# A change to a kernel

A Trainium2 kernel in raw Bass. Each change is traced through the code before it is run; then its result is given, and at the end why.

## The inputs

From the reference program:

~~~python
kernel_name = 'mk_gnn_preln_d4_gnn_r8_1a58f6'
~~~

The reference program's inputs, by name, type and shape:

~~~text
x: float32 [1250, 512]
src: int32 [40000]
dst: int32 [40000]
edge_attr_20: float32 [40000, 20]
edge_attr_4: float32 [40000, 4]
edge_type_32: int32 [40000]
edge_weight: float32 [40000]
edge_weight1: float32 [40000, 1]
L0_gnn_bases: float32 [8, 512, 512]
L0_gnn_w_comp: float32 [32, 8]
L0_gnn_h_bias: float32 [512]
L1_gnn_W1: float32 [512, 512]
L1_gnn_b1: float32 [512]
L1_gnn_W2: float32 [512, 512]
L1_gnn_b2: float32 [512]
L2_gnn_w_in2f_s: float32 [128, 32]
L2_gnn_w_in2f_v: float32 [128, 32]
L2_gnn_W1: float32 [20, 32]
L2_gnn_b1: float32 [32]
L2_gnn_W2: float32 [32, 192]
L2_gnn_b2: float32 [192]
L2_gnn_w_f2o1_s: float32 [64, 128]
L2_gnn_w_f2o1_v: float32 [64, 128]
L2_gnn_w_f2o2_s: float32 [128, 128]
L2_gnn_w_f2o2_v: float32 [128, 128]
L3_gnn_label: int32 [1]
L3_gnn_W1_l: float32 [512, 512]
L3_gnn_W1_r: float32 [512, 512]
L3_gnn_b1: float32 [512]
L3_gnn_W2_l: float32 [512, 512]
L3_gnn_W2_r: float32 [512, 512]
L3_gnn_b2: float32 [512]
~~~

## The kernel

This version passes the check below. Parts that the changes do not touch are left out, as marked.

~~~python
import concourse.bass as bass
from concourse import mybir
from contextlib import ExitStack
P = 128
NODES, FEAT, EDGES = 1250, 512, 40000
BLOCKS = -(-NODES // P)
LAST = NODES - (BLOCKS - 1) * P
HALF = BLOCKS // 2
KIN = FEAT // P
CHUNKS = 320
REAL_CHUNKS = -(-EDGES // P)
TAIL = EDGES - (REAL_CHUNKS - 1) * P
# ... lines 13 to 17 left out
HOTW = max(P, AWIN)
# ... lines 19 to 21 left out
RING = 8
QUAD = 4
PAIRS = 3
LAPS = REAL_CHUNKS // (4 * RING)
ATTS = 4
STEPS = 81
PLACES = STEPS * QUAD
RADIALS = -(-STEPS // QUAD)
# ... lines 30 to 34 left out
RAD, HID = 20, 32
MSG = 256
# ... lines 37 to 42 left out
GROUPS = [(0, 3 * P), (3 * P, 6 * P), (6 * P, NODES)]
TURNED = KIN * len(GROUPS)
UPPER_FIRST = [9, 5, 6, 7, 8, 0, 1, 2, 3, 4]
ADJ_ORDER = [9, 0, 5, 1, 6, 2, 7, 3, 8, 4]
# ... lines 47 to 52 stand in the diff
PACK = 1 << 16
OFFSET = 1 << 24
assert EDGES // P + BLOCKS <= PLACES
assert (EDGES - (SELF * BLOCKS - 1) * P) // P + BLOCKS <= STEPS * (QUAD - 1) and SELF * BLOCKS <= STEPS
def rows(n):
    return P if n < BLOCKS - 1 else LAST
# ... lines 59 to 61 left out
    def up(self):
        self.n = self.n + 1
        return 1
def graph_layers(nc, src, dst, dst_next, etype, norm, attr, x, bases, w_comp, h_bias, g_w1, g_b1, g_w2, g_b2,
# ... lines 66 to 69 left out
    i32, u16 = mybir.dt.int32, mybir.dt.uint16
    ALU, ACT = mybir.AluOpType, mybir.ActivationFunctionType
    h_rows = nc.dram_tensor("h_rows", (NODES, FEAT), f32).ap()
# ... lines 73 to 78 stand in the diff
            return scope.enter_context(nc.sbuf_tensor(name, shape, dt))
        def sem(name):
            return ctx.enter_context(nc.semaphore(name))
        ident = sb(ctx, "ident", [P, P], f32)
        ones = sb(ctx, "ones", [P, P], f32)
        below = sb(ctx, "below", [P, P], bf16)
        ones_b = sb(ctx, "ones_b", [P, P], bf16)
        iota_a = sb(ctx, "iota_a", [P, HOTW], f16)
        src_i = sb(ctx, "src_i", [P, CHUNKS], i32)
        dst_i = sb(ctx, "dst_i", [P, CHUNKS], i32)
# ... lines 89 to 97 left out
        stat6 = sb(ctx, "stat6", [P, BLOCKS, 6], f32)
        mv = sb(ctx, "mv", [P, BLOCKS, 2], f32)
        std = sb(ctx, "std", [P, BLOCKS], f32)
        rstd = sb(ctx, "rstd", [P, BLOCKS], f32)
        nmr = sb(ctx, "nmr", [P, BLOCKS], f32)
# ... lines 103 to 105 left out
        epsb = sb(ctx, "epsb", [P, 1], f32)
        iota_w = sb(ctx, "iota_w", [P, 16], f32)
# ... lines 108 to 113 stand in the diff
        x_in = zk[KIN - 1][:, 0:BLOCKS * FEAT].rearrange("p (n f) -> p n f", f=FEAT)
        coef_scope = ExitStack()
        coef = sb(coef_scope, "coef", [P, CHUNKS, BASES], f32)
        offs = sb(coef_scope, "offs", [P, CHUNKS], f16)
        part = ExitStack()
        gath = sb(part, "gath", [P, RING, FEAT], f32)
        idx = sb(part, "idx", [P, 2, 2 * RING], i32)
        hit = sb(part, "hit", [P, 2, QUAD, WIN], f32)
        shared = ExitStack()
        et_i = sb(shared, "et_i", [QUAD * SLICES, ETS * P], i32)
        shared.close()
        shared = ExitStack()
        et_1 = sb(shared, "et_1", [P, 2, ETS * P], bf16)
        shared.close()
        shared = ExitStack()
# ... lines 129 to 135 left out
        wc_part = sb(part, "wc_part", [P, 3, QUAD * BASES], bf16)
        rel_id = sb(part, "rel_id", [P, 1], f32)
# ... lines 138 to 149 stand in the diff
        cnt = sb(part, "cnt", [P, BLOCKS, DSTP], u16)
        xt = sb(part, "xt", [P, 2, FEAT], f32)
# ... lines 152 to 170 left out
        late = ExitStack()
        shared = ExitStack()
# ... lines 173 to 175 left out
        xs = sb(late, "xs", [P, BLOCKS, FEAT], f32)
        shared = ExitStack()
# ... lines 178 to 181 left out
        shared = ExitStack()
# ... lines 183 to 207 stand in the diff
        at = sb(late, "at", [P, 2, QUAD, QUAD, ROW], f32)
        agg = sb(late, "agg", [P, BLOCKS * MSG], f32)
        flat = sb(late, "flat", [P, 14 * P], f32)
        low = sb(late, "low", [P, 2, FEAT], f32)
        src_of = sb(late, "src_of", [P, 2, QUAD * QUAD, 1], i32)
        at_t = sb(late, "at_t", [P, QUAD * P], f32)
        iota_h = sb(late, "iota_h", [P, P], f32)
        w1_blk = sb(late, "w1_blk", [P, P], f32)
        w2_blk = sb(late, "w2_blk", [P, QUAD * P], f32)
        b1_c = sb(late, "b1_c", [P, 1], f32)
        b2_f = sb(late, "b2_f", [3, 2, P], f32)
        b2_r = sb(late, "b2_r", [P, P], bf16)
# ... lines 220 to 228 stand in the diff
        agg_t = flat[:, 4 * P:8 * P].rearrange("p (a j n) -> p a j n", a=2, j=2)
        ssp = flat[:, 8 * P:14 * P].rearrange("p (a j n) -> p a j n", a=2, j=3)
        sv_t = at[:, :, :, :, :].rearrange("p a s c w -> p a s (c w)")
        u_out = agg[:, BLOCKS * P:2 * BLOCKS * P].rearrange("p (n f) -> p n f", f=P)
        w1_t = [xt[:, 0, :], xt[:, 1, :], z[:, 3, 4, 0:FEAT], z[:, 3, 5, 0:FEAT]]
        ps_all = ctx.enter_context(nc.psum_tensor("ps", [P, 8, 512], f32))
        ps = [ps_all[:, i, :] for i in range(8)]
        acc = ps_all[:, 3:8, :].rearrange("p i n -> p (i n)")
        def semaphores(names):
# ... lines 238 to 243 stand in the diff
        ld_base = semaphores("ld_base0 ld_base1 ld_base2 ld_base3")
        ld_xl, ld_xz, ld_xh, st_x = semaphores("ld_xl ld_xz ld_xh st_x")
        ld_att, st_att = semaphores("ld_att0 ld_att1 ld_att2 ld_att3"), semaphores("st_att0 st_att1 st_att2 st_att3")
        ld_at = semaphores("ld_at0 ld_at1")
        st_o = semaphores("st_o0 st_o1")
        gathered = [sem(f"gathered{i}") for i in range(RING)]
        u_in = [sem(f"u_in{i}") for i in range(RING)]
        const, zero_ok, cnt_in, hit_ok, g_o, ga_o, z_zero, z_zero_a, et_hot, win_out, win_pe, cnt_pe, coef_pe, coef_ok, fit_ok = semaphores(
            "const zero_ok cnt_in hit_ok g_o ga_o z_zero z_zero_a et_hot win_out win_pe cnt_pe coef_pe coef_ok fit_ok")
        src_ok, hot_abs, hot_src = semaphores("src_ok hot_abs hot_src")
        ln_stat, ln_std, ln_rs, ln_h = semaphores("ln_stat ln_std ln_rs ln_h")
        idx_ok, spread_ok, z_pe, z_add = semaphores("idx_ok spread_ok z_pe z_add")
        edges_done = sem("edges_done")
        in_ok, rank_pe, rank_ok, cnt_zero = semaphores("in_ok rank_pe rank_ok cnt_zero")
# ... lines 258 to 261 left out
        adj_act, adj_ok, deg_pe, deg_ok, deg_sq, dis_ok, bias_ok, low_ok = semaphores(
            "adj_act adj_ok deg_pe deg_ok deg_sq dis_ok bias_ok low_ok")
        h_row, tr_pe, ht_ok, lin_pe, hi_ok, agg_pe, pr_pe, out_ok = semaphores(
            "h_row tr_pe ht_ok lin_pe hi_ok agg_pe pr_pe out_ok")
        u_pe, u_ev, t_pe, t_act, h_pe, h_act, h_ok, w_pe, y_ok, p_ok, v_ok, m_ok, m_pe, agg_ok, pre_ok = semaphores(
            "u_pe u_ev t_pe t_act h_pe h_act h_ok w_pe y_ok p_ok v_ok m_ok m_pe agg_ok pre_ok")
        q_t, q_ev, q_o, q_act, q_ok, q_pe, q_x = semaphores("q_t q_ev q_o q_act q_ok q_pe q_x")
        dve_o, act_o = semaphores("dve_o act_o")
        at_free, near_pe, near_ev, node_pe, node_ok = semaphores("at_free near_pe near_ev node_pe node_ok")
        ld_w1, ld_mu, ld_w3, ld_next, split_ok = semaphores("ld_w1 ld_mu ld_w3 ld_next split_ok")
        TURN = (5, 4)
        HT = [0, BLOCKS, BLOCKS + TURNED, 2 * BLOCKS + TURNED, 3 * BLOCKS + TURNED, 3 * BLOCKS + 2 * TURNED]
        AGG = [0, TURNED, TURNED + BLOCKS, 2 * TURNED + BLOCKS, 2 * TURNED + 2 * BLOCKS]
        def ht_of(q):
            return q if q < BLOCKS else q + TURNED
        OCT = 2 * QUAD
# ... lines 278 to 299 left out
        LOW_OCT, LOW_APART = counted(tile_end(LOWER + 6)) // OCT + 1, 5
# ... lines 301 to 303 left out
        ATT_DONE = [16 * len([t for t in range(REAL_CHUNKS) if t // QUAD % ATTS == slot]) for slot in range(ATTS)]
        def steps(eng, n, first, last, body, skip=0):
            for i in range(skip, first):
                body(i)
            with eng.Fori(first, n - last) as i:
                body(i)
            for i in range(n - last, n):
# ... lines 311 to 320 stand in the diff
            for st in range(STEPS // 8 * 8, STEPS):
                body(st, st // QUAD, st % 2, st % 8)
# ... lines 323 to 332 left out
        def after(eng, s, value):
            if not isinstance(value, int) or value > 0:
                eng.wait_ge(s, value)
        block = ctx.enter_context(nc.Block())
        @block.sync
        def _(sp):
# ... lines 339 to 372 left out
            for g in range(REAL_QUADS // ATTS * ATTS, REAL_QUADS):
                attributes(g, g % ATTS, g // ATTS)
# ... lines 375 to 387 stand in the diff
                    sp.wait_ge(t_pe, qn - 1)
                    sp.wait_ge(y_ok, qn - 1)
                sp.dma_start(at[:, par, :, :, :].rearrange("p s c w -> p (s c w)"),
                             slots[bass.ds(qn * QUAD * QUAD * P, QUAD * QUAD * P), :].rearrange(
# ... lines 392 to 397 stand in the diff
                sp.dma_start(ov_t[2 * HID * i:2 * HID * (i + 1), :], m_ov).then_inc(ld_mq, 16)
# ... lines 399 to 413 stand in the diff
            sp.dma_start(wb[:, :, :], s_w2r.rearrange("(k p) f -> p k f", p=P)).then_inc(ld_mq, 16)
            for n in range(BLOCKS):
                sp.wait_ge(out_ok, AGG[3] + n + 1)
                sp.dma_start(out[n * P:n * P + rows(n), :], low[0:rows(n), n % 2, :]).then_inc(st_o[n % 2], 16)
# ... lines 418 to 420 left out
        def _(act):
            def normed_rows(k, i, n, src_t, to):
                r = rows(n)
                act.wait_ge(ln_rs, BLOCKS * k + i + 1)
                return nc.scalar.activation(to, src_t[0:r, n, :], ACT.Relu, bias=nmr[0:r, n:n + 1], scale=rstd[0:r, n:n + 1])
            def std_of(k, i, n):
                r = rows(n)
                act.wait_ge(ln_stat, BLOCKS * k + i + 1)
                nc.scalar.activation(std[0:r, n:n + 1], mv[0:r, n, 1:2], ACT.Sqrt, bias=epsb[0:r, :]).then_inc(ln_std, 1)
            def row_slot(q, n):
                after(act, tr_pe, q - RING_H + 1)
                return hr[0:rows(n), q % RING_H, :]
            def evacuate_transposed(q, n):
                r = rows(n)
                act.wait_ge(tr_pe, q + 1)
                nc.scalar.activation(ht[:, :, n * P:n * P + r],
                                     ps[TURN[q % 2]][:, :].rearrange("p (k c) -> p k c", k=KIN)[:, :, 0:r], ACT.Copy)\
                    .then_inc(ht_ok, 1)
# ... lines 439 to 536 left out
            for i in range(BLOCKS + 4):
# ... lines 538 to 550 left out
                if i >= 4:
# ... lines 552 to 557 left out
                    if i == 4:
                        act.dma_start(b_a[:, 0:KIN], g_b1).then_inc(ld_w12, 16)
                        act.dma_start(b_b[:, :], g_b2.to_broadcast([P, FEAT])).then_inc(ld_w12, 16)
            act.dma_start(wa[:, :, :], g_w2.rearrange("(k p) f -> p k f", p=P)).then_inc(ld_w12, 16)
# ... lines 562 to 586 stand in the diff
                    nc.scalar.activation(at_t[:, :], ps[2][:, :], ACT.Abs, bias=row_neg[:, :]).then_inc(act_o, 1)
                    act.wait_ge(act_o, 3 * (r + 1) + 3)
                    nc.scalar.activation(hot_u[:, :], at_t[:, :], ACT.Relu, bias=1.0, scale=-1.0).then_inc(near_ev, 1)
                if more(r + 1) and s8 % QUAD == 3:
# ... lines 591 to 597 stand in the diff
                    act.wait_ge(w_pe, st + 2)
                    act.wait_ge(y_ok, rn + 1)
                    after(act, m_ok, st)
                    for c in range(QUAD):
                        q = (s8 + 1) % QUAD * QUAD + c
                        last = nc.scalar.activation(py[:, 1 - par, c, :], ps[1 - par][:, c * P:c * P + 2 * HID],
                                                    ACT.Copy, scale=yr[:, rpar, q, 0:1])
                    last.then_inc(p_ok, 1)
                if more(r + 1) and s8 % QUAD == 0:
                    act.wait_ge(t_pe, r + 2)
                    after(act, h_pe, r + 1)
                    nc.scalar.activation(at_t[:, :], ps[2][:, :], ACT.Copy).then_inc(t_act, 1)
                if more(r + 1) and s8 % QUAD == 1:
                    act.wait_ge(h_pe, r + 2)
                    after(act, h_ok, r + 1)
                    nc.scalar.activation(soft[:, 1, :], ps[2][:, :], ACT.Relu, bias=b1_c[:, :])
                    nc.scalar.activation(soft[:, 0, :], ps[2][:, :], ACT.Abs, bias=b1_c[:, :]).then_inc(act_o, 1)
                    act.wait_ge(act_o, 3 * (r + 1) + 1)
# ... lines 616 to 623 stand in the diff
                nc.scalar.activation(agg[:, i * 512:(i + 1) * 512], ps[3 + i], ACT.Copy).then_inc(agg_ok, 1)
# ... lines 625 to 675 left out
        def _(pool):
            nc.gpsimd.iota(pid_i[:, 0:1], pattern=[[0, 1]], base=0, channel_multiplier=1)
            nc.gpsimd.iota(pid[:, :], pattern=[[0, 1]], base=0, channel_multiplier=1,
                           allow_small_or_imprecise_dtypes=True)
            nc.gpsimd.iota(col_id, pattern=[[1, P]], base=0, channel_multiplier=0,
                           allow_small_or_imprecise_dtypes=True)
            nc.gpsimd.iota(iota_a[:, :], pattern=[[1, HOTW]], base=0, channel_multiplier=0,
                           allow_small_or_imprecise_dtypes=True)
            nc.gpsimd.iota(iota_w[:, :], pattern=[[1, 16]], base=0, channel_multiplier=0,
                           allow_small_or_imprecise_dtypes=True)
            nc.gpsimd.memset(ones[:, :], 1.0)
# ... lines 687 to 692 stand in the diff
            pool.wait_ge(cnt_in, 2)
# ... lines 694 to 715 left out
            def rest_of_program(skip):
# ... lines 717 to 720 left out
                def scatter_lap(i, turn_of, chunks=2 * OCT):
# ... lines 722 to 724 left out
                    for c in range(chunks):
# ... lines 726 to 732 left out
                        nc.gpsimd.indirect_dma_start(
                            out=slots, out_offset=bass.IndirectOffsetOnAxis(
                                ap=idx_s[0:r, turn_of, c:c + 1], axis=0),
                            in_=att_of[slot][0:r, c % QUAD, :], in_offset=None).then_inc(st_att[slot], 16)
                laps = REAL_CHUNKS // (2 * OCT)
                copy_slots(0, 0)
                with pool.Fori(0, laps // 2) as i:
                    for turn_of in range(2):
# ... lines 741 to 761 stand in the diff
                        last = (s8 - 2) % RING
                        pool.wait_ge(u_in[last], in_reg(pool, lap_u(st - 2, last, QUAD - skip)))
                        pool.sem_inc(at_free, 1)
# ... lines 765 to 771 stand in the diff
                    gather_dst(st, st % 2, st % 8)
# ... lines 773 to 801 left out
        def _(pe):
# ... lines 803 to 817 left out
            for i in range(2 * SLICES):
# ... lines 819 to 825 stand in the diff
                for g in range(half * ETS // 2, (half + 1) * ETS // 2):
# ... lines 827 to 891 left out
            def layers(upper, lower, graph, near):
                def transpose_rows(q, n, vectors=False):
                    r = rows(n)
                    pe.wait_ge(h_row, q + 1)
                    after(pe, ht_ok, ht_of(q) - 1)
                    bank, h = ps[TURN[q % 2]], hr[0:r, q % RING_H, :]
                    for k in range(KIN):
                        part = h[:, k - 1 + P:FEAT:3] if vectors and k else h[:, k * P:(k + 1) * P]
                        last = nc.tensor.transpose(bank[:, k * P:k * P + r], part, ident[0:r, 0:r])
                    last.then_inc(tr_pe, 1)
# ... lines 902 to 908 left out
                def aggregate(lap, n, bank, order=range(BLOCKS)):
                    r = rows(n)
                    for i, s in enumerate(order):
                        if n == 0:
                            if lap == 0:
                                pe.wait_ge(adj_ok, i + 1)
                            pe.wait_ge(split_ok, lap * BLOCKS + (UPPER_FIRST.index(s) if lap == 0 else i) + 1)
                        for part in (upper, lower):
                            last = mm(bank[0:r, :], graph[0:rows(s), s, n * P:n * P + r], part[0:rows(s), s, :],
                                      start=(i == 0 and part is upper), stop=(i == BLOCKS - 1 and part is lower))
                    last.then_inc(agg_pe, 1)
# ... lines 920 to 963 left out
                def u_product(n):
                    r = rows(n)
                    pe.wait_ge(ht_ok, HT[2] + n + 1)
                    if n == 0:
                        pe.wait_ge(split_ok, 2 * BLOCKS)
                    after(pe, u_ev, n - 1)
                    for j in range(4):
# ... lines 971 to 986 stand in the diff
                        skip_runtime_bounds_check_because="counted on the chip")[1]
                def message(st, r, par, s8):
# ... lines 989 to 1025 left out
                    if valid(st):
# ... lines 1027 to 1029 left out
                        else:
                            place = load_places(seg_i[0:1, bass.ds(st * QUAD, QUAD)])
                        pe.wait_ge(m_ok, st + 1)
# ... lines 1033 to 1046 stand in the diff
                pe.wait_ge(ld_mq, 16 * 5)
                pe.wait_ge(agg_ok, HALF)
# ... lines 1049 to 1157 left out
        def _(dve):
# ... lines 1159 to 1223 left out
            v.tensor_reduce(inside[:, :], tmp_b, mybir.AxisListType.X, ALU.add).then_inc(cnt_in, 1)
            v.scalar_tensor_tensor(tmp_a, tmp_a, float(BLOCKS), tmp_i, ALU.mult, ALU.add)\
                .then_inc(dve_o, n_v.up())
# ... lines 1227 to 1233 stand in the diff
                dve.wait_ge(wc_up, 1)
                v.tensor_tensor(wc_blk[:, :], wc_blk[:, :], wc_part[:, 0, :], ALU.subtract).then_inc(wc_low, 1)
            def split_rest():
                dve.wait_ge(wc_low, 1)
                dve.wait_ge(wc_up, 2)
                v.tensor_tensor(wc_part[:, 2, :], wc_blk[:, :], wc_part[:, 1, :], ALU.subtract).then_inc(wc_ok, 1)
# ... lines 1240 to 1255 left out
            def beside(i):
                if i == 1:
# ... lines 1258 to 1263 stand in the diff
                    coefficients(i - 3)
# ... lines 1265 to 1273 left out
            v.tensor_reduce(near_n[:, 0:BLOCKS], near_hot, mybir.AxisListType.X, ALU.add).then_inc(dve_o, n_v.up())
# ... lines 1275 to 1277 left out
            for i in range(BLOCKS, 2 * SLICES + 2):
# ... lines 1279 to 1285 stand in the diff
                    dve.wait_ge(dve_o, n_v.n)
# ... lines 1287 to 1487 left out
            def sum_blocks():
# ... lines 1489 to 1495 left out
                for i, (a, b) in enumerate(((0, HALF * P), (HALF * P, NODES))):
                    last = v.tensor_tensor(deg_part[i], cnt_sum[:, 0, a:b], cnt_sum[:, 4, a:b], ALU.add)
                last.then_inc(cnt_done, 1)
            shared_waits = n_v.n
            def layers(graph, near):
# ... lines 1501 to 1509 left out
                def scaled(n):
                    return dis[0:rows(n), n:n + 1]
# ... lines 1512 to 1541 left out
                for s in range(HALF):
# ... lines 1543 to 1545 left out
                    if not near:
                        v.tensor_copy(graph[:, above, :], cnt[:, above, 0:NODES]).then_inc(dve_o, n_v.up())
                        dve.wait_ge(dve_o, n_v.n)
                    diag = graph[0:r, above, above * P:above * P + r]
                    v.tensor_tensor(diag, diag.bitcast(f32), ident[0:r, 0:r], ALU.add).then_inc(adj_ok, 1)
                    v.tensor_copy(graph[:, s, :], cnt[:, s, 0:NODES]).then_inc(dve_o, n_v.up())
                    lower_part(HALF + s, UPPER_FIRST[HALF + s], scaled(UPPER_FIRST[HALF + s]))
# ... lines 1553 to 1558 stand in the diff
                        r = rows(n)
                        last = v.tensor_tensor(xs[0:r, n, :], xs[0:r, n, :], b_b[0:r, :], ALU.add)
# ... lines 1561 to 1590 left out
                v.tensor_scalar(seg_i[:, :], seg_g, float(MSG), None, ALU.mult).then_inc(dve_o, n_v.up())
                lower_part(2 * BLOCKS - 1, BLOCKS - 1, scaled(BLOCKS - 1))
                def second(n):
                    r = rows(n)
                    dve.wait_ge(agg_pe, AGG[1] + n + 1)
# ... lines 1596 to 1650 stand in the diff
                    y = yr[:, rpar, q:q + QUAD, 1:4].unsqueeze(3).broadcast_to([P, QUAD, 3, HID])
# ... lines 1652 to 1674 left out
                def message(st, r, par, s8):
                    rpar = (s8 // QUAD + 1) % 2
                    if more(r + 1) and s8 % QUAD == 3:
                        dve.wait_ge(h_act, r + 2)
                        after(dve, w_pe, st - QUAD + 1)
                        v.scalar_tensor_tensor(hid[:, rpar, :], soft[:, 0, :], -LOG2, soft[:, 1, :],
                                               ALU.add, ALU.add).then_inc(h_ok, 1)
                    if valid(st):
                        messages(st, r, par, s8)
                    if more(r + 1) and s8 % QUAD == 0:
                        dve.wait_ge(ld_at[rpar], loaded(r + 1, rpar))
                        after(dve, near_pe, 2 * (r + 1) - 1)
                        v.tensor_copy(dst_b[:, :, :], at[:, rpar, :, 0, DSTC:DSTC + 1].bitcast(i32))
                        if not isinstance(r, int) or r >= 1:
                            dve.wait_ge(m_ok, st)
                            dve.wait_ge(p_ok, st)
                        v.tensor_scalar(src_of[:, rpar, :, :], slot_words(rpar, SRCC, SRCC + 1).bitcast(i32), P - 1, None,
                                        ALU.bitwise_and)
# ... lines 1693 to 1698 stand in the diff
                    v.tensor_copy(agg[:, i * 512:(i + 1) * 512], ps[3 + i]).then_inc(agg_ok, 1)
                dve.wait_ge(ld_mq, 16 * 5)
                v.tensor_scalar(os_t[HID:2 * HID, :], os_t[HID:2 * HID, :], IS3, None, ALU.mult).then_inc(q_x, 1)
# ... lines 1702 to 1820 left out
        m_w2=np.asarray(L2_gnn_W2).reshape(HID, HID, 6)[:, :, order].transpose(0, 2, 1).reshape(HID, 4 * HID),
        m_b2=np.asarray(L2_gnn_b2).reshape(HID, 6)[:, order].T.reshape(1, 4 * HID),
# ... lines 1823 to 1835 left out
~~~

## The check

Each version is built for the chip and then run in the instruction-level simulator with its race detector on. The run must end, and the outputs must be finite and agree with the reference within bounds. A version can fail by a data race, a semaphore race, a deadlock, NaN or inf, wrong values, a read of memory that it has not written, or a refusal by the build. The simulator fills memory that was never written with NaN and refuses most reads of bytes that still belong to an earlier tile.

## Change 1, to the kernel above

~~~diff
--- before.py
+++ after.py
@@ -47,6 +47,7 @@
 ETS = 8
 SLICES = CHUNKS // QUAD // ETS
 NEAR_CHUNKS, SELF = 94, 8
+SOON, SOON_BLOCKS, SOON_CHUNKS = 4, 5, 215
 DONE_BY = [106, 148, 180, 207, 231]
 JOINS = [0, 20, 26, 52, 52, 84, 84, 84, 84, 84]
 BANKS = [4, 5, 6, 3, 4, 0, 1, 2, 3, 4]
@@ -73,6 +74,7 @@
     x1_rows = nc.dram_tensor("x1_rows", (HALF * P, FEAT), f32).ap()
     slots = nc.dram_tensor("slots", (SLOTS, ROW), f32).ap()
     u_rows = nc.dram_tensor("u_rows", (NODES, P), f32).ap()
+    u_soon = nc.dram_tensor("u_soon", (SOON_BLOCKS * P, P), f32).ap()
     ctx = ExitStack()
     with ctx:
         def sb(scope, name, shape, dt):
@@ -108,6 +110,7 @@
         sized_i = sb(ctx, "sized_i", [P, 2], i32)
         one_off = sb(ctx, "one_off", [P, 2], f32)
         turn = sb(ctx, "turn", [P, 2], f32)
+        row_neg = sb(ctx, "row_neg", [P, 1], f32)
         z_scope = ExitStack()
         z = sb(z_scope, "z", [P, KIN, BASES, DSTP], f32)
         zk = [z[:, k, :, :].rearrange("p b d -> p (b d)") for k in range(KIN)]
@@ -138,12 +141,13 @@
         pid = sb(part, "pid", [P, 1], f32)
         pid_i = sb(part, "pid_i", [P, 2], i32)
         inside = sb(part, "inside", [P, 1], f32)
-        near_n = sb(part, "near_n", [P, BLOCKS + 1 + HALF], f32)
-        near_b = sb(part, "near_b", [1, BLOCKS + 2 + HALF], f32)
+        near_n = sb(part, "near_n", [P, BLOCKS + 3 + HALF], f32)
+        near_b = sb(part, "near_b", [1, BLOCKS + 4 + HALF], f32)
         part.close()
         tmp_a, tmp_b, tmp_i = gath[:, 7, 0:CHUNKS], gath[:, 6, 0:CHUNKS], gath[:, 5, 0:CHUNKS].bitcast(i32)
         win_f, col_id = gath[0:1, 4, 0:CHUNKS], gath[:, 3, 0:P]
         near_hot = gath[:, 0, :].bitcast(bf16)[:, 0:BLOCKS * NEAR_CHUNKS].rearrange("p (s t) -> p s t", s=BLOCKS)
+        soon_hot = gath[:, 1, :].bitcast(bf16)[:, 0:SOON_CHUNKS]
         next_i, rising = gath[:, 2, 0:CHUNKS].bitcast(i32), gath[:, 1, 0:CHUNKS]
         coef_scope.close()
         part = ExitStack()
@@ -183,25 +187,25 @@
         hl = sb(shared, "hl", [P, BLOCKS, FEAT], f32r)
         hr = sb(shared, "hr", [P, RING_H, FEAT], f32)
         shared.close()
-        hot_u = sb(late, "hot_u", [P, QUAD * P], bf16)
-        u_near = sb(late, "u_near", [P, 3, P], bf16)
-        u_left = sb(late, "u_left", [P, 320], f32)
+        sb(late, "spare_0", [P, 768], f32)
         py = sb(late, "py", [P, 2, QUAD, 2 * HID], f32)
         vy = sb(late, "vy", [P, QUAD, 3, HID], f32)
         v_sum = sb(late, "v_sum", [P, QUAD, HID], f32)
         sw = sb(late, "sw", [P, QUAD, HID], f32)
-        yr = sb(late, "yr", [P, 2, QUAD * QUAD, 4], f32)
+        sb(late, "spare_1", [P, P], f32)
         msg = sb(late, "msg", [P, 2, QUAD, MSG], f32)
         hot = sb(late, "hot", [P, 2, QUAD, P], f32)
-        soft = sb(late, "soft", [P, 2, QUAD * P], f32)
-        hid = sb(late, "hid", [P, 2, QUAD * P], f32)
+        sb(late, "spare_2", [P, 4 * QUAD * P], f32)
+        shared = ExitStack()
+        u_first = sb(shared, "u_first", [P, RING, QUAD + 1, P], f32)
+        shared.close()
         wa = sb(late, "wa", [P, KIN, FEAT], f32)
-        seg_i = sb(late, "seg_i", [1, PLACES], i32)
         wb = sb(late, "wb", [P, KIN, FEAT], f32)
         b_a = sb(late, "b_a", [P, FEAT], f32)
         b_b = sb(late, "b_b", [P, FEAT], f32)
         ws_t = sb(late, "ws_t", [P, HID], f32)
         wv_t = sb(late, "wv_t", [P, HID], f32)
+        sb(late, "spare_3", [P, PLACES], f32)
         shared = ExitStack()
         ht2 = sb(shared, "ht2", [P, KIN, NODES], f32)
         shared.close()
@@ -220,9 +224,15 @@
         b2_p = sb(late, "b2_p", [3, 3, P], bf16)
         ident_b = sb(late, "ident_b", [P, P], bf16)
         dst_b = sb(late, "dst_b", [P, QUAD, 1], bf16)
-        row_neg = sb(late, "row_neg", [P, 1], f32)
         seg_k = sb(late, "seg_k", [1, BLOCKS], f32)
+        hid = sb(late, "hid", [P, 2, QUAD * P], f32)
+        hot_u = sb(late, "hot_u", [P, QUAD * P], bf16)
+        u_near = sb(late, "u_near", [P, 3, P], bf16)
+        yr = sb(late, "yr", [P, 2, QUAD * QUAD, 4], f32)
+        u_left = sb(late, "u_left", [P, P], f32)
         late.close()
+        soft = low
+        seg_i = flat[0:1, QUAD * P:QUAD * P + PLACES].bitcast(i32)
         by_node = hr[:, :, :].rearrange("p s f -> p (s f)")[:, 0:NODES]
         seg_f, seg_g = (t[0:1, 0:PLACES] for t in (at_t, flat))
         os_t, ov_t, qs_t, qv_t = (flat[:, P * i:P * (i + 1)] for i in range(4))
@@ -238,6 +248,7 @@
             return [sem(n) for n in names.split()]
         ld_tab, ld_wc, ld_bias, st_h, st_zero, ld_w12, st_u, ld_mp, ld_mq, ld_x1 = semaphores(
             "ld_tab ld_wc ld_bias st_h st_zero ld_w12 st_u ld_mp ld_mq ld_x1")
+        st_soon = sem("st_soon")
         ld_x = semaphores("ld_xp0 ld_xp1 ld_xp2 ld_xp3 ld_xp4")
         ld_et, ld_norm, row_ok, sel_ok, et_ok, et_pe, wc_ok, wc_up, wc_low = semaphores(
             "ld_et ld_norm row_ok sel_ok et_ok et_pe wc_ok wc_up wc_low")
@@ -311,10 +322,13 @@
                 body(i)
         def valid(st):
             return not isinstance(st, int) or 0 <= st < STEPS
-        FIRST_BODY = (-QUAD, -1, 0, QUAD)
-        def message_steps(eng, body, first=-QUAD):
-            for st in range(first, 8):
-                body(st, st // QUAD, st % 2, st % 8)
+        def at_step(st):
+            return st, st // QUAD, st % 2, st % 8
+        def u_ring(st):
+            return u_first if isinstance(st, int) and st < RING else u
+        def message_steps(eng, body):
+            for st in range(8):
+                body(*at_step(st))
             with eng.Fori(1, STEPS // 8) as i:
                 for s8 in range(8):
                     body(i * 8 + s8, i * 2 + s8 // QUAD, s8 % 2, s8)
@@ -375,13 +389,6 @@
             sp.wait_ge(adj_ok, BLOCKS)
             for slot in range(ATTS):
                 sp.wait_ge(st_att[slot], ATT_DONE[slot])
-            sp.wait_ge(cnt_zero, 2)
-            for c in range(QUAD):
-                h = slice(HID * c, HID * (c + 1))
-                sp.dma_start(w1_blk[HID * c:HID * c + RAD, h], m_w1).then_inc(ld_mp, 16)
-                sp.dma_start(w2_blk[h, P * c:P * (c + 1)], m_w2).then_inc(ld_mp, 16)
-                sp.dma_start(b1_c[h, :], m_b1).then_inc(ld_mp, 16)
-            sp.dma_start(b2_f[:, 0, :], m_b2.to_broadcast([3, P])).then_inc(ld_mp, 16)
             def sorted_quad(qn, par):
                 if not isinstance(qn, int) or qn >= 2:
                     sp.wait_ge(at_free, qn - 1)
@@ -392,6 +399,11 @@
                                  "(p t) w -> p (t w)", p=P)).then_inc(ld_at[par], 16)
             for qn in range(2):
                 sorted_quad(qn, qn)
+            def sorted_pair(i):
+                for par in range(2):
+                    sorted_quad(2 * i + par, par)
+            steps(sp, RADIALS // 2, 1, 0, sorted_pair, skip=1)
+            sorted_quad(RADIALS - 1, 0)
             sp.wait_ge(u_ev, BLOCKS)
             sp.dma_start(os_t[0:2 * HID, :], m_os).then_inc(ld_mq, 16)
             for i in range(2):
@@ -399,15 +411,11 @@
             sp.dma_start(qs_t, m_qs).then_inc(ld_mq, 16)
             sp.dma_start(qv_t, m_qv).then_inc(ld_mq, 16)
             sp.wait_ge(out_ok, AGG[2])
+            sp.wait_ge(m_ok, RING)
             for t, w in ((wa, s_w1l), (wb, s_w1r)):
                 sp.dma_start(t[:, :, :], w.rearrange("(k p) f -> p k f", p=P)).then_inc(ld_w3, 16)
             sp.dma_start(b_a[:, 0:KIN], s_b1).then_inc(ld_w3, 16)
             sp.dma_start(b_b[:, :], s_b2.to_broadcast([P, FEAT])).then_inc(ld_w3, 16)
-            def sorted_pair(i):
-                for par in range(2):
-                    sorted_quad(2 * i + par, par)
-            steps(sp, RADIALS // 2, 1, 0, sorted_pair, skip=1)
-            sorted_quad(RADIALS - 1, 0)
             sp.wait_ge(lin_pe, 3 * BLOCKS)
             sp.dma_start(wa[:, :, :], s_w2l.rearrange("(k p) f -> p k f", p=P)).then_inc(ld_w3, 16)
             sp.wait_ge(pr_pe, TURNED)
@@ -562,25 +570,18 @@
             act.wait_ge(adj_ok, BLOCKS)
             act.dma_start(ws_t[:, :], m_ws).then_inc(ld_mu, 16)
             act.dma_start(wv_t[:, :], m_wv).then_inc(ld_mu, 16)
+            act.wait_ge(cnt_zero, 2)
+            for c in range(QUAD):
+                h = slice(HID * c, HID * (c + 1))
+                act.dma_start(w1_blk[HID * c:HID * c + RAD, h], m_w1).then_inc(ld_mp, 16)
+                act.dma_start(w2_blk[h, P * c:P * (c + 1)], m_w2).then_inc(ld_mp, 16)
+                act.dma_start(b1_c[h, :], m_b1).then_inc(ld_mp, 16)
+            act.dma_start(b2_f[:, 0, :], m_b2.to_broadcast([3, P])).then_inc(ld_mp, 16)
+            nc.scalar.preload_act_table_set("natural_log_exp_and_others")
             act.wait_ge(ld_w12, 48)
             turned(0, ht, ACT.Relu)
             for n in range(BLOCKS):
                 upper_part(BLOCKS + n, n, dis[0:rows(n), n:n + 1])
-            scale_b = P ** -0.5
-            for n in range(BLOCKS + 2):
-                if n < BLOCKS:
-                    std_of(2, n, n)
-                    normed_rows(2, n, n, xs, row_slot(BLOCKS + n, n)).then_inc(h_row, 1)
-                if 1 <= n < BLOCKS + 1:
-                    evacuate_transposed(BLOCKS + n - 1, n - 1)
-                if n >= 2:
-                    m = n - 2
-                    r = rows(m)
-                    act.wait_ge(u_pe, m + 1)
-                    nc.scalar.activation(u_out[0:r, m, :], ps[6 + m % 2][0:r, 0:P], ACT.Copy, scale=scale_b)\
-                        .then_inc(u_ev, 1)
-                    act.wait_ge(u_ev, m + 1)
-                    act.dma_start(u_rows[m * P:m * P + r, :], u_out[0:r, m, :]).then_inc(st_u, 16)
             def radial(st, r, par, s8):
                 if more(r + 1) and s8 % QUAD == 2:
                     act.wait_ge(near_pe, 2 * (r + 1) + 1)
@@ -591,7 +592,7 @@
                     half = (s8 // QUAD + 1) % 2 * QUAD
                     act.wait_ge(near_pe, 2 * (r + 1) + 2)
                     after(act, m_ok, st - 3)
-                    nc.scalar.activation(u[:, half:half + QUAD, 0, :], ps[2].rearrange("p (s f) -> p s f", f=P), ACT.Copy)\
+                    nc.scalar.activation(u_ring(st + 1)[:, half:half + QUAD, 0, :], ps[2].rearrange("p (s f) -> p s f", f=P), ACT.Copy)\
                         .then_inc(near_ev, 1)
                 if valid(st + 1):
                     rn, rpar = (r + (s8 + 1) // QUAD - s8 // QUAD, (s8 + 1) // QUAD % 2)
@@ -616,8 +617,35 @@
                     nc.scalar.activation(soft[:, 0, :], soft[:, 0, :], ACT.Exp, scale=-1.0).then_inc(act_o, 1)
                     act.wait_ge(act_o, 3 * (r + 1) + 2)
                     nc.scalar.activation(soft[:, 0, :], soft[:, 0, :], ACT.Ln, bias=1.0).then_inc(h_act, 1)
-            nc.scalar.preload_act_table_set("natural_log_exp_and_others")
-            act.wait_ge(ld_mp, 16 * 13)
+            scale_b = P ** -0.5
+            for n in range(BLOCKS + 2):
+                if n < BLOCKS:
+                    r = rows(n)
+                    act.wait_ge(ln_stat, 2 * BLOCKS + n + 1)
+                    nc.scalar.activation(std[0:r, n:n + 1], mv[0:r, n, 1:2], ACT.Ln, bias=epsb[0:r, :]).then_inc(deg_sq, 1)
+                    act.wait_ge(deg_sq, n + 2)
+                    nc.scalar.activation(rstd[0:r, n:n + 1], std[0:r, n:n + 1], ACT.Exp, scale=-0.5).then_inc(ln_std, 1)
+                    normed_rows(2, n, n, xs, row_slot(BLOCKS + n, n)).then_inc(h_row, 1)
+                if 1 <= n < BLOCKS + 1:
+                    evacuate_transposed(BLOCKS + n - 1, n - 1)
+                if n >= 2:
+                    m = n - 2
+                    r = rows(m)
+                    act.wait_ge(u_pe, m + 1)
+                    nc.scalar.activation(u_out[0:r, m, :], ps[6 + m % 2][0:r, 0:P], ACT.Copy, scale=scale_b)\
+                        .then_inc(u_ev, 1)
+                    act.wait_ge(u_ev, m + 1)
+                    act.dma_start(u_rows[m * P:m * P + r, :], u_out[0:r, m, :]).then_inc(st_u, 16)
+                    if m < SOON_BLOCKS:
+                        act.dma_start(u_soon[m * P:m * P + r, :], u_out[0:r, m, :]).then_inc(st_soon, 16)
+                if n == 6:
+                    radial(*at_step(-4))
+                if n == 7:
+                    act.wait_ge(ld_mp, 16 * 13)
+                    radial(*at_step(-3))
+                if n == 8:
+                    radial(*at_step(-2))
+            radial(*at_step(-1))
             message_steps(act, radial)
             act.wait_ge(m_pe, STEPS + 1)
             for i in range(0, HALF, 2):
@@ -687,6 +715,8 @@
             nc.gpsimd.memset(ones_b[:, :], 1.0)
             nc.gpsimd.memset(epsb[:, :], EPS)
             nc.gpsimd.memset(slot_i[:, :], 0)
+            nc.gpsimd.iota(row_neg[:, :], pattern=[[0, 1]], base=0, channel_multiplier=-1,
+                           allow_small_or_imprecise_dtypes=True)
             nc.gpsimd.memset(wc_blk[:, :], 0.0).then_inc(const, 1)
             nc.gpsimd.iota(et_sel[:, :, :, :], pattern=[[QUAD, SLICES], [1, QUAD], [0, RELS]], base=0,
                            channel_multiplier=-1, allow_small_or_imprecise_dtypes=True).then_inc(row_ok, 1)
@@ -741,21 +771,15 @@
                         scatter_lap(i * 2 + turn_of, turn_of)
                 scatter_lap(laps - 1, 0)
                 scatter_lap(laps, 1, REAL_CHUNKS - laps * 2 * OCT)
-                pool.wait_ge(adj_ok, BLOCKS)
-                for slot in range(ATTS):
-                    pool.wait_ge(st_att[slot], ATT_DONE[slot])
-                nc.gpsimd.iota(row_neg[:, :], pattern=[[0, 1]], base=0, channel_multiplier=-1,
-                               allow_small_or_imprecise_dtypes=True)
-                nc.gpsimd.iota(iota_h[:, :], pattern=[[1, P]], base=0, channel_multiplier=0,
-                               allow_small_or_imprecise_dtypes=True)
-                nc.gpsimd.memset(w1_blk[:, :], 0.0)
-                nc.gpsimd.memset(w2_blk[:, :], 0.0).then_inc(cnt_zero, 1)
-                pool.wait_ge(st_u, 16 * BLOCKS)
                 def gather_dst(st, par, s8):
                     if not valid(st):
                         return
                     there, used = in_reg(pool, lap16(st, s8)), in_reg(pool, st - RING + 1)
-                    pool.wait_ge(st_u, 16 * BLOCKS)
+                    soon = bool(skip) and isinstance(st, int) and st < SOON
+                    if soon:
+                        pool.wait_ge(st_soon, 16 * SOON_BLOCKS)
+                    else:
+                        pool.wait_ge(st_u, 16 * BLOCKS)
                     pool.wait_ge(ld_at[s8 // QUAD], there)
                     after(pool, m_ok, used)
                     if s8 % QUAD == 1 and not (isinstance(st, int) and st < QUAD):
@@ -765,7 +789,7 @@
                     at_i = at[:, s8 // QUAD, s8 % QUAD, :, :].bitcast(i32)
                     for c in range(skip, QUAD):
                         nc.gpsimd.indirect_dma_start(
-                            out=u[:, s8, c + 1 - skip, :], out_offset=None, in_=u_rows,
+                            out=u_ring(st)[:, s8, c + 1 - skip, :], out_offset=None, in_=u_soon if soon else u_rows,
                             in_offset=bass.IndirectOffsetOnAxis(ap=at_i[:, c, DSTC:DSTC + 1], axis=0))\
                             .then_inc(u_in[s8], 16)
                 for st in range(8):
@@ -819,7 +843,7 @@
                 j, half = i // 2, i % 2
                 if i == BLOCKS:
                     pe.wait_ge(cnt_in, 3)
-                    mm(ps[6][0:1, 1:BLOCKS + 2 + HALF], ones[:, 0:1], near_n[:, :], start=True, stop=True).then_inc(cnt_pe, 1)
+                    mm(ps[6][0:1, 1:BLOCKS + 4 + HALF], ones[:, 0:1], near_n[:, :], start=True, stop=True).then_inc(cnt_pe, 1)
                 pe.wait_ge(et_hot, i + 1)
                 if i >= 6:
                     pe.wait_ge(coef_ok, j - 2)
@@ -971,16 +995,6 @@
                         last = mm(ps[6 + n % 2][0:r, j * HID:(j + 1) * HID], ht[:, j, n * P:n * P + r],
                                   (ws_t if j == 0 else wv_t)[:, :], start=True, stop=True)
                     last.then_inc(u_pe, 1)
-                for n in range(BLOCKS + 2):
-                    if n < BLOCKS:
-                        after(pe, out_ok, AGG[1] + n - 3)
-                        aggregate(1, n, ps[(3 + TURNED + n) % 4])
-                    if n == 2:
-                        pe.wait_ge(ld_mu, 32)
-                    if 1 <= n < BLOCKS + 1:
-                        transpose_rows(BLOCKS + n - 1, n - 1, vectors=True)
-                    if n >= 2:
-                        u_product(n - 2)
                 def load_places(ap):
                     return nc.values_load_multi_w_load_instructions(
                         ap, engines=[mybir.EngineType.PE], min_val=0, max_val=MSG * (BLOCKS - 1),
@@ -1033,14 +1047,30 @@
                         for c in range(QUAD):
                             last = mm(acc[:, bass.ds(place[c], MSG)], hot[:, par, c, :], msg[:, par, c, :], start=False, stop=False)
                         last.then_inc(m_pe, 1)
+                for n in range(BLOCKS + 2):
+                    if n < BLOCKS:
+                        after(pe, out_ok, AGG[1] + n - 2)
+                        aggregate(1, n, ps[(3, 0, 1)[n % 3]])
+                    if n == 2:
+                        pe.wait_ge(ld_mu, 32)
+                    if 1 <= n < BLOCKS + 1:
+                        transpose_rows(BLOCKS + n - 1, n - 1, vectors=True)
+                    if n >= 2:
+                        u_product(n - 2)
+                    if n == 6:
+                        message(*at_step(-4))
+                    if n == 7:
+                        pe.wait_ge(ld_mp, 16 * 13)
+                        message(*at_step(-3))
+                    if n == 8:
+                        message(*at_step(-2))
                 pe.wait_ge(out_ok, AGG[2])
-                message(*FIRST_BODY)
-                pe.wait_ge(ld_mp, 16 * 13)
                 pe.wait_ge(pre_ok, 4)
+                message(*at_step(-1))
                 pe.wait_ge(u_ev, BLOCKS)
                 for i in range(3, 8):
                     mm(ps[i], ones_b[0:1, :], agg[0:1, 0:256].bitcast(bf16), start=True, stop=False)
-                message_steps(pe, message, 1 - QUAD)
+                message_steps(pe, message)
                 for i in range(3, 8):
                     last = mm(ps[i], ones_b[0:1, :], agg[0:1, 0:256].bitcast(bf16), start=False, stop=True)
                 last.then_inc(m_pe, 1)
@@ -1227,7 +1257,7 @@
             dve.wait_ge(dve_o, n_v.n)
             v.tensor_scalar(acol[:, :], tmp_a, -1.0, float(AWIN), ALU.max, ALU.min).then_inc(cnt_in, 1)
             dve.wait_ge(cnt_pe, 1)
-            v.tensor_scalar(near_b[0:1, BLOCKS + 1 + HALF:BLOCKS + 2 + HALF], ps[6][0:1, 0:1], EDGES - 0.5, None, ALU.is_ge)
+            v.tensor_scalar(near_b[0:1, BLOCKS + 3 + HALF:BLOCKS + 4 + HALF], ps[6][0:1, 0:1], EDGES - 0.5, None, ALU.is_ge)
             dve.wait_ge(ld_et, 16)
             v.tensor_copy(et_b[:, :], et_i[:, :]).then_inc(et_ok, 1)
             def split_weights():
@@ -1258,6 +1288,15 @@
                     for n in range(HALF):
                         v.tensor_scalar(near_n[:, BLOCKS + 1 + n:BLOCKS + 2 + n], dst_i[:, DONE_BY[n]:DONE_BY[n] + 1],
                                         (n + 1) * P - 0.5, float(SELF), ALU.is_ge, ALU.mult)
+                    v.tensor_scalar(near_n[:, BLOCKS + 1 + HALF:BLOCKS + 2 + HALF], dst_i[:, SOON_CHUNKS - 1:SOON_CHUNKS],
+                                    SOON_BLOCKS * P - 0.5, float(SELF), ALU.is_lt, ALU.mult)
+                    v.tensor_scalar(soon_hot, tmp_i[:, 0:SOON_CHUNKS], 0.0, None, ALU.is_equal).then_inc(dve_o, n_v.up())
+                    dve.wait_ge(dve_o, n_v.n)
+                    v.tensor_reduce(near_n[:, BLOCKS + 2 + HALF:BLOCKS + 3 + HALF], soon_hot, mybir.AxisListType.X, ALU.add)\
+                        .then_inc(dve_o, n_v.up())
+                    dve.wait_ge(dve_o, n_v.n)
+                    v.tensor_scalar(near_n[:, BLOCKS + 2 + HALF:BLOCKS + 3 + HALF], near_n[:, BLOCKS + 2 + HALF:BLOCKS + 3 + HALF],
+                                    -(QUAD - 1.0) * SOON, None, ALU.add)
                 if i == 2:
                     split_weights()
                 if i >= 3:
@@ -1279,7 +1318,7 @@
                 coefficients(i)
                 if i == BLOCKS:
                     dve.wait_ge(cnt_pe, 2)
-                    v.tensor_scalar(near_b[0:1, 0:BLOCKS + 1 + HALF], ps[6][0:1, 1:BLOCKS + 2 + HALF], SELF * P - 0.5, None, ALU.is_ge)\
+                    v.tensor_scalar(near_b[0:1, 0:BLOCKS + 3 + HALF], ps[6][0:1, 1:BLOCKS + 4 + HALF], SELF * P - 0.5, None, ALU.is_ge)\
                         .then_inc(dve_o, n_v.up())
                     dve.wait_ge(dve_o, n_v.n)
                     v.tensor_reduce(fit_f[:, :], near_b[:, :], mybir.AxisListType.X, ALU.min).then_inc(dve_o, n_v.up())
@@ -1553,6 +1592,9 @@
                     dve.wait_ge(dve_o, n_v.n)
                     diag = graph[0:P, s, s * P:(s + 1) * P]
                     v.tensor_tensor(diag, diag.bitcast(f32), ident[:, :], ALU.add).then_inc(adj_ok, 1)
+                v.memset(w1_blk[:, :], 0.0)
+                v.memset(w2_blk[:, :], 0.0).then_inc(cnt_zero, 1)
+                v.tensor_copy(iota_h[:, :], iota_a[:, 0:P])
                 def add_bias(read):
                     dve.wait_ge(h_row, read)
                     for n in range(BLOCKS):
@@ -1596,55 +1638,12 @@
                     v.scalar_tensor_tensor(xs[0:r, n, :], ps[(3 + TURNED + n) % 4][0:r, :], scaled(n), xs[0:r, n, :],
                                            ALU.mult, ALU.add).then_inc(out_ok, 1)
                     dve.wait_ge(out_ok, AGG[1] + n + 1)
-                for n in range(BLOCKS):
-                    r = rows(n)
-                    second(n)
-                    v.bn_stats(stat6[0:r, n, :], xs[0:r, n, :]).then_inc(dve_o, n_v.up())
-                    dve.wait_ge(dve_o, n_v.n)
-                    v.bn_aggr(mv[0:r, n, :], stat6[0:r, n, :]).then_inc(ln_stat, 1)
-                    dve.wait_ge(ln_std, 2 * BLOCKS + n + 1)
-                    v.reciprocal(rstd[0:r, n:n + 1], std[0:r, n:n + 1]).then_inc(dve_o, n_v.up())
-                    dve.wait_ge(dve_o, n_v.n)
-                    v.scalar_tensor_tensor(nmr[0:r, n:n + 1], mv[0:r, n, 0:1], -1.0, rstd[0:r, n:n + 1],
-                                           ALU.mult, ALU.mult).then_inc(ln_rs, 1)
-                dve.wait_ge(ld_mp, 16 * 13)
-                b2, left = b2_f[:, 0, :], b2_f[:, 1, :]
-                v.memset(b2_r[:, :], 0.0)
-                v.tensor_copy(b2_p[:, 0, :], b2).then_inc(dve_o, n_v.up())
-                dve.wait_ge(dve_o, n_v.n)
-                v.tensor_tensor(left, b2, b2_p[:, 0, :], ALU.subtract).then_inc(dve_o, n_v.up())
-                dve.wait_ge(dve_o, n_v.n)
-                v.tensor_copy(b2_p[:, 1, :], left).then_inc(dve_o, n_v.up())
-                dve.wait_ge(dve_o, n_v.n)
-                v.tensor_tensor(b2_p[:, 2, :], left, b2_p[:, 1, :], ALU.subtract).then_inc(dve_o, n_v.up())
-                dve.wait_ge(dve_o, n_v.n)
-                v.tensor_scalar(b2_r[0:3, :], b2_p[:, 0, :], ident[0:3, 0:1], None, ALU.mult).then_inc(dve_o, n_v.up())
-                for i in (1, 2):
-                    dve.wait_ge(dve_o, n_v.n)
-                    v.scalar_tensor_tensor(b2_r[0:3, :], b2_p[:, i, :], ident[0:3, i:i + 1], b2_r[0:3, :], ALU.mult, ALU.add)\
-                        .then_inc(dve_o, n_v.up())
-                dve.wait_ge(dve_o, n_v.n)
-                dve.sem_inc(pre_ok, 1)
-                v.tensor_copy(ident_b[:, :], ident[:, :])
-                dve.wait_ge(u_ev, 1)
-                v.tensor_copy(u_near[:, 0, :], u_out[:, 0, :]).then_inc(pre_ok, 1)
-                dve.wait_ge(pre_ok, 2)
-                v.tensor_tensor(u_left[:, 0:P], u_out[:, 0, :], u_near[:, 0, :], ALU.subtract).then_inc(dve_o, n_v.up())
-                dve.wait_ge(dve_o, n_v.n)
-                v.tensor_copy(u_near[:, 1, :], u_left[:, 0:P]).then_inc(dve_o, n_v.up())
-                dve.wait_ge(dve_o, n_v.n)
-                v.tensor_tensor(u_near[:, 2, :], u_left[:, 0:P], u_near[:, 1, :], ALU.subtract).then_inc(pre_ok, 1)
-                v.memset(agg[0:1, 0:512], 0.0).then_inc(pre_ok, 1)
-                for n in range(BLOCKS):
-                    diag = graph[0:rows(n), n, n * P:n * P + rows(n)]
-                    last = v.tensor_tensor(diag, diag.bitcast(f32), ident[0:rows(n), 0:rows(n)], ALU.subtract)
-                last.then_inc(adj_ok, 1)
                 def slot_words(rpar, a, b):
                     return at[:, rpar, :, :, :].rearrange("p s c w -> p (s c) w")[:, :, a:b]
                 def messages(st, r, par, s8):
                     first = 0 if near else 1
-                    us = u[:, s8, first:first + QUAD, 0:HID]
-                    uv = u[:, s8, first:first + QUAD, HID:P].rearrange("p c (y f) -> p c y f", y=3)
+                    us = u_ring(st)[:, s8, first:first + QUAD, 0:HID]
+                    uv = u_ring(st)[:, s8, first:first + QUAD, HID:P].rearrange("p c (y f) -> p c y f", y=3)
                     out_v = msg[:, par, :, 2 * HID:MSG].rearrange("p c (y f) -> p c y f", y=3)
                     w = ps[par][:, :].rearrange("p (c w) -> p c w", c=QUAD)
                     rpar, q = s8 // QUAD % 2, s8 % QUAD * QUAD
@@ -1693,6 +1692,51 @@
                         v.tensor_tensor(yr[:, rpar, :, :], slot_words(rpar, YCOL, YCOL + 4),
                                         slot_words(rpar, RCUT, RCUT + 1).broadcast_to([P, QUAD * QUAD, 4]), ALU.mult)\
                             .then_inc(y_ok, 1)
+                dve.wait_ge(ld_mp, 16 * 13)
+                b2, left = b2_f[:, 0, :], b2_f[:, 1, :]
+                v.memset(b2_r[:, :], 0.0)
+                v.tensor_copy(b2_p[:, 0, :], b2).then_inc(dve_o, n_v.up())
+                dve.wait_ge(dve_o, n_v.n)
+                v.tensor_tensor(left, b2, b2_p[:, 0, :], ALU.subtract).then_inc(dve_o, n_v.up())
+                dve.wait_ge(dve_o, n_v.n)
+                v.tensor_copy(b2_p[:, 1, :], left).then_inc(dve_o, n_v.up())
+                dve.wait_ge(dve_o, n_v.n)
+                v.tensor_tensor(b2_p[:, 2, :], left, b2_p[:, 1, :], ALU.subtract).then_inc(dve_o, n_v.up())
+                dve.wait_ge(dve_o, n_v.n)
+                v.tensor_scalar(b2_r[0:3, :], b2_p[:, 0, :], ident[0:3, 0:1], None, ALU.mult).then_inc(dve_o, n_v.up())
+                for i in (1, 2):
+                    dve.wait_ge(dve_o, n_v.n)
+                    v.scalar_tensor_tensor(b2_r[0:3, :], b2_p[:, i, :], ident[0:3, i:i + 1], b2_r[0:3, :], ALU.mult, ALU.add)\
+                        .then_inc(dve_o, n_v.up())
+                dve.wait_ge(dve_o, n_v.n)
+                dve.sem_inc(pre_ok, 1)
+                v.tensor_copy(ident_b[:, :], ident[:, :])
+                v.memset(agg[0:1, 0:512], 0.0).then_inc(pre_ok, 1)
+                for n in range(BLOCKS):
+                    r = rows(n)
+                    second(n)
+                    v.bn_stats(stat6[0:r, n, :], xs[0:r, n, :]).then_inc(dve_o, n_v.up())
+                    dve.wait_ge(dve_o, n_v.n)
+                    v.bn_aggr(mv[0:r, n, :], stat6[0:r, n, :]).then_inc(ln_stat, 1)
+                    dve.wait_ge(ln_std, 2 * BLOCKS + n + 1)
+                    v.scalar_tensor_tensor(nmr[0:r, n:n + 1], mv[0:r, n, 0:1], -1.0, rstd[0:r, n:n + 1],
+                                           ALU.mult, ALU.mult).then_inc(ln_rs, 1)
+                    if n == 4:
+                        dve.wait_ge(u_ev, 1)
+                        v.tensor_copy(u_near[:, 0, :], u_out[:, 0, :]).then_inc(pre_ok, 1)
+                        dve.wait_ge(pre_ok, 3)
+                        v.tensor_tensor(u_left[:, 0:P], u_out[:, 0, :], u_near[:, 0, :], ALU.subtract).then_inc(dve_o, n_v.up())
+                        dve.wait_ge(dve_o, n_v.n)
+                        v.tensor_copy(u_near[:, 1, :], u_left[:, 0:P]).then_inc(dve_o, n_v.up())
+                        dve.wait_ge(dve_o, n_v.n)
+                        v.tensor_tensor(u_near[:, 2, :], u_left[:, 0:P], u_near[:, 1, :], ALU.subtract).then_inc(pre_ok, 1)
+                    if n == 7:
+                        message(*at_step(-4))
+                message(*at_step(-1))
+                for n in range(BLOCKS):
+                    diag = graph[0:rows(n), n, n * P:n * P + rows(n)]
+                    last = v.tensor_tensor(diag, diag.bitcast(f32), ident[0:rows(n), 0:rows(n)], ALU.subtract)
+                last.then_inc(adj_ok, 1)
                 message_steps(dve, message)
                 dve.wait_ge(m_pe, STEPS + 1)
                 for i in range(1, HALF, 2):
~~~

### Trace

1. The hunks, in order.
 - Constants `SOON=4`, `SOON_BLOCKS=5`, `SOON_CHUNKS=215`; DRAM tensor `u_soon` of 640 rows; semaphore `st_soon`.
 - `row_neg` moves to the permanent scope; `near_n` goes to 10+3+5=18 columns, `near_b` to 19; `soon_hot` aliases `gath[:,1,:]`.
 - The late layout moves: `hot_u`, `u_near`, `yr`, `u_left`, `hid` go to the end; spares are added; `u_first` overlays the start of `wa`; `soft = low`; `seg_i` becomes a view of `flat`.
 - `message_steps` now starts at 0, with `at_step` and `u_ring` as helpers.
 - SP: the radial weight loads move to ACT; the `sorted_pair` loop moves ahead of the later weight loads; `m_ok >= RING` guards `wa`/`wb`.
 - ACT: LayerNorm 2 uses Ln/Exp; radial steps -4..-1 are interleaved.
 - Pool: `row_neg` iota early; the `iota_h`/memset block is removed; gathers use `u_soon`.
 - PE: a wider count matmul; banks (3,0,1) for aggregation 1; message steps interleaved.
 - DVE: fit columns, memsets, and the preamble reordered.

2. Layout of the aliases. `spare_0` has 768 fp32 columns, replacing `hot_u` (512 bf16 = 256 words), `u_near` (384 bf16 = 192) and `u_left` (320): 768, equal. `spare_1` is 128 for `yr` (2*16*4=128). `spare_2` is 2048 for `soft` plus `hid` (1024 each). `spare_3` is PLACES=324 for `seg_i`. So `wa` keeps its place within the late scope and `wb` onward shifts down by the room of `seg_i` until `spare_3` restores it. `u_first` needs 8*5*128=5120 words from the `wa` start: `wa` 2048, `wb` 2048, `b_a` 512, `b_b` 512 = 5120 exactly. It ends before `ws_t`, so the `u_product` weights are not overlaid.

3. Appended at the end: `hid` 1024, `hot_u` 256, `u_near` 192, `yr` 128, `u_left` 128 = 1728 words, or 6912 bytes, less `row_neg`. The late total cannot be formed because `ht` and other declarations are omitted. `soft = low` has shape [P,2,512], equal to the old `soft`. `seg_i` occupies `flat` words 512..836, beginning at `agg_t` (512..1024); `seg_f` is in `at_t` and `seg_g` is `flat[0:324]`, disjoint from 512. `agg_t` is used in the final stage, whose users follow the `m_pe` end. The matrix loads fill words 0..512. No overlap with `seg_i` is seen there.

4. Does `low` collide with `soft`? In layer 1, `low` is the DVE/ACT staging area of the turned aggregation, and later of the output. The first radial ACT write to `soft` is step -3, at n==7, after `near_pe`-dependent work. `lower_part` calls for 2*BLOCKS-1 precede `second` on DVE, and `second(n)` completes before normalisation at n. `low` as output staging comes in the last layer. Readers finish before the writes: `split_ok` 2*BLOCKS is waited before `u_product(0)`. This closes.

5. `u_first` over `wa`, `wb`, `b_a`, `b_b`. The first ACT write is at step -1, after all of `radial`'s interleaved loop; gather steps 0..3 can begin when `st_soon >= 80`, issued after block 4. At that moment `wa` held `g_w2`; `b_b` is consumed in `add_bias` before `second`. `wa` (`g_w2`) is used by linear products before aggregation 1. `u_ev` 5 needs `u_pe` 5, hence every linear product on PE precedes it in order, and `u_product(0)` waits `split_ok, 2*BLOCKS`, which follows evacuation. Old reads are therefore complete. Later loads into `wa` wait `m_ok >= 8`, after messages 0..7. Message st uses `u_ring(st)` for st<8, and `m_ok` 8 marks message 7's write after its reads. For the non-skip path the same applies. The SP loop's `sorted_quad` blocks also come earlier. `wa`/`wb` are read by DVE alone in messages, and the ACT copy into `u_first` at step st+1=0 and 4 precedes. Closes.

6. Gather indices. `u_soon` has 640 rows; the gather reads DSTC indices of quads st<4 with `skip`. The fit test: `dst_i[:,214] < 639.5` scaled by 8, summed over 128 partitions, must be >= 8*128-0.5: all 128 pass. The second new column counts `tmp_i==0` over the first 215 chunks, adds -(3)*4=-12 per partition; the sum of the counts must be >= 1023.5+1536. That is count-12 >= 8 per partition on average, so at least 2560 edges; `near_hot` has the like threshold idea. Non-self places of four steps are 3*4*128=1536, but the requirement should be that non-self among the first chunks be at least 1536, with `tmp_i` at that moment deciding whether zero means non-self. The definition of `tmp_i` is in omitted lines. The true condition is sum(count)-1536 >= 1023.5. A failing fit takes the other path, which the `skip` argument selects, so the values remain right.

7. `soon_hot` is `gath[:,1,:]`, and `rising` is also `gath[:,1,0:CHUNKS]`. The write is at `beside(1)`; `rising` belongs to the earlier ordering check. Both are DVE users as far as printed; `tmp_b` reduction precedes. `near_n` columns 16 and 17 are written before the final `dve_o` sequence. The last `tensor_scalar` to column 17 carries no increment, while PE reads after `cnt_in >= 3`. The producer of that third increment lies in omitted lines after `beside`, on DVE. The column-16 and `DONE_BY` writes also carry none, and the next reduce's wait covers only earlier instructions. The existing `DONE_BY` writes relied on a later DVE increment; DVE queues are FIFO per the Trainium skill, and a later instruction's completion marks them.

8. Column arithmetic: `ps[6][0:1,1:14+5]` is 18 wide, equal to `near_n`; `near_b[0:18]` takes it, `near_b[18:19]` the is_ge flag. Consistent.

9. Weight blocks. DVE memsets `w1_blk`, `w2_blk`, increments `cnt_zero`. The old code incremented `cnt_zero` on Pool, and SP waited for 2; ACT now waits for 2. The first increment elsewhere is unchanged. `w1_blk` may overlay storage of the scatter ring; the removed Pool wait was `adj_ok, BLOCKS` and `st_att`. Is the scatter wait lost for those addresses? The DVE memset follows adjacency, but `st_att` has no visible DVE wait: SP waits `st_att` before loading `at`. `att_of` definitions are omitted, so whether `w1_blk`, `iota_h`, or the appended `hid`, `hot_u`, `yr` share them is undetermined. `low` lies between `at` and `w1_blk` in the layout, and the attribute buffers cannot be placed by printed lines alone.

10. PE banks. Aggregation 1 on PE writes banks `(3, 0, 1)[n % 3]`: n=0→3, 1→0, 2→1, 3→3. DVE `second(n)` reads `ps[(3 + TURNED + n) % 4]` where TURNED=4*3=12: (15+n)%4: n=0→3, 1→0, 2→1, 3→2. The printed context line in `second` keeps this expression and is not altered in the diff. At n=3 PE writes bank 3 and DVE reads bank 2.

11. Does bank 2 hold anything at n=3? The old form wrote `(3 + TURNED + n) % 4` on PE too, which matched. After the change, block 3's sum is in bank 3 and DVE reads bank 2, stale from earlier work; n=4 PE writes bank 0 and DVE reads 3; n=5 PE bank 1, DVE reads 0. Is there a second definition? The hunk shows `second` with the context line unchanged, and 1596 onward is the changed region, so it governs.

12. Ordering of that mismatch. PE at n=3 waits `out_ok >= AGG[1]+1`, after DVE's read of bank 3. At n=4 PE writes bank 0 after `out_ok` AGG[1]+2. DVE's `second(4)` reads bank 3 after `agg_pe` for n=4, while PE may proceed to n=5 in bank 1, then n=6 in bank 3 only after `out_ok` AGG[1]+4, that is `second(3)` done. DVE `second(4)` waits `agg_pe` AGG[1]+5 and reads bank 3, which PE can write for n=6 once `second(3)` has finished: PE n=6 needs `out_ok` AGG[1]+4, which does not include `second(4)`. So reading bank 3 by DVE and writing it by PE are unordered. Likewise `second(5)` reads bank 0 while PE n=7 writes bank 0 after `out_ok` AGG[1]+5 only. Also bank 2: the transposes at n==6 write `ps[2]`, and DVE's `second(7)` reads bank (22%4)=2, with PE's radial steps in bank 2 at n=6..8 unordered to it.

13. The Trainium skill states that two engines on one PSUM bank and quadrant at once collide. These pairs are a conflict the race detector can flag: PE's n=6 group follows n=5 and `transpose_rows`, while DVE `second(4)` needs only `agg_pe` of n=4. PE n=6 is held by `second(3)`, so in time `second(4)` may well finish first, yet nothing orders it. Even without detection, block 3's result comes from bank 2 and the output is wrong.

14. Weighing. Wrong data is certain if the context line stands; the unordered PSUM access is a property of the semaphores and is met during the run, before output comparison. The forecast is a data race on banks 3, 0 or 2 between PE and DVE, with wrong values next.

Verdict before the run: it fails with a data race (chance of passing: 7 in 100).

### Result

The version failed with a data race.

~~~text
PsumBankConflict: PSUM bank conflict (core 0): DVE READ(ps) and the earlier PE WRITE(ps) both use PSUM bank 2, partitions 0-31, and nothing orders them: the earlier instruction is PE instruction #2766 and engine DVE is only synchronized with PE instructions through #2757.
Prior Instruction I-8510 :  PE Matmult wait:S[t_act]>=1 out=[dt.float32@ps_set+1024:[[4096, 128], [1, 512]]] in=[dt.float32@at_t_set:[[512, 128], [1, 512]], dt.float32@w1_blk_set:[[128, 128], [1, 128]]] start_tensor_calc=True stop_tensor_calc=True tile_size=(128, 128) tile_position=(0, 0)  update:S[h_pe]++1
Current Instruction I-19133 : DVE TensorScalarPtr wait:S[agg_pe]>=20 out=[dt.float32@xs_set+3584:[[5120, 128], [1, 512]]] in=[dt.float32@ps_set+1024:[[4096, 128], [1, 512]], dt.float32@dis_set+7:[[10, 128], [1, 1]], dt.float32@xs_set+3584:[[5120, 128], [1, 512]]] op0=AluOpType.mult reverse0=False op1=AluOpType.add reverse1=False apply_transpose=False is_tensor_scalar_addr=False is_scalar_tensor_tensor=True is_tensor_tensor_scan=False negate_second_output=False  update:S[out_ok]++1
~~~

## Trying a fix

Step 12 found this: with TURNED 12, `second(7)` reads `ps[2]`. The message's `dis` offset 7, `xs` offset 3584 = 7*512 and `agg_pe` 20 = 12+8 identify that read; the `w1_blk` matmul is the early PE radial step. The reader must adopt `(3, 0, 1)[n % 3]`.

~~~diff
--- before.py
+++ after.py
@@ -1636,5 +1636,5 @@
                     r = rows(n)
                     dve.wait_ge(agg_pe, AGG[1] + n + 1)
-                    v.scalar_tensor_tensor(xs[0:r, n, :], ps[(3 + TURNED + n) % 4][0:r, :], scaled(n), xs[0:r, n, :],
+                    v.scalar_tensor_tensor(xs[0:r, n, :], ps[(3, 0, 1)[n % 3]][0:r, :], scaled(n), xs[0:r, n, :],
                                            ALU.mult, ALU.add).then_inc(out_ok, 1)
                     dve.wait_ge(out_ok, AGG[1] + n + 1)
~~~

Block n is now read from the bank its aggregation wrote. Block n+3 reuses that bank after `out_ok` reaches `AGG[1] + n + 1`, exactly `second(n)`'s increment; bank 2 is left to the radial steps, and step -1 waits for `AGG[2]`. No count or space changes. The remaining risk is a fault the first one hid, in the moved buffers or left-out waits, so a pass is likely but not sure. Chance of passing: 77 in 100.

The patched version passed the check.

The run confirms that the shared expression removes the conflict and that no further fault shows in the simulator; the patched version was not run on a chip. The patch cures the fault: the reader takes each block from the bank PE filled. It adds no wait and gives up no part of the change. The other hunks passed together; none is proven alone.

## Why change 1 failed

A reader of rotating PSUM banks must follow its producer's rotation; the Trainium skill (PSUM) says that two engines on one bank and quadrant at once collide. In the passing kernel both sides used one four-bank formula, and `pe.wait_ge(out_ok, AGG[2])` stood before the radial steps. A chip is harmed too: the code reads the wrong bank for blocks 3 to 9 on any schedule.

The trace in hindsight. The trace's forecast was right. Steps 10 and 12 decided it, with "`second(7)` reads bank (22%4)=2" against PE's radial steps.

For the pairs it names, step 12 is false in "So reading bank 3 by DVE and writing it by PE are unordered", and in "after `out_ok` AGG[1]+5 only" for bank 0. In iteration 5 `transpose_rows` waits `h_row` for block 4, which ACT raises after `ln_rs`, after `second(4)`; iteration 6 does the same for block 5. It missed `second(8)` and `aggregate(9)`, both on bank 3, which no printed wait orders. Step 13's "yet nothing orders it" falls with it. In step 12 "at n=6..8 unordered" is too wide: PE work of iteration 6 precedes `aggregate(7)`, so `agg_pe` covers it, and the radial step of iteration 8 follows `transpose_rows`, which waits `h_row` for block 7, raised after `second(7)`. Step 4's "after `near_pe`-dependent work" is false too: at step -3 ACT waits `h_pe`, and `radial` first waits `near_pe` at step -2.

Steps 3, 6, 7 and 9 rested in part on left-out lines; the patched version passes, which settles them for the simulated run only. Step 11's wrong bank is a second effect of the same line, absent from the patched version.

To carry over. When a change alters which PSUM bank a producer rotates through, compute the bank index on both producer and consumer for every trip, and check what else now uses each of those banks. Before calling a pair unordered, follow indirect waits through other engines.
